# A change to a kernel

A Trainium2 kernel in Tile for eight cores. Each change is traced through the code before it is run; then its result is given, and at the end why.

## The inputs

From the reference program:

~~~python
kernel_name = 'mk_sandwich_d1_jaxref_r4_da72ca'
_drawn_inputs = setup_float32
def setup_float32(seed: int=0):
    np.random.seed(seed)
    _w = jnp.asarray
    def _L0_attn_setup():
        import jax, jax.numpy as jnp
        import numpy as np
        DIM = 256
        DIM_HEAD = 64
        HEADS = DIM // DIM_HEAD
        B, N = (2, 512)
        LN_EPS = 1e-05
        RMS_EPS = 1e-08
        def _rmsnorm(x, gamma):
            d = x.shape[-1]
            norm = jnp.linalg.norm(x, axis=-1, keepdims=True) * d ** (-0.5)
            return x / jnp.maximum(norm, RMS_EPS) * gamma
        def _layernorm(x, gamma, beta):
            mu = jnp.mean(x, axis=-1, keepdims=True)
            var = jnp.var(x, axis=-1, keepdims=True)
            return (x - mu) * jax.lax.rsqrt(var + LN_EPS) * gamma + beta
        key = jax.random.key(0)
        ks = jax.random.split(key, 8)
        s = DIM ** (-0.5)
        return {'x': jax.random.normal(ks[0], (B, N, DIM), dtype=jnp.float32), 'ln_gamma': jnp.ones((DIM,), jnp.float32), 'ln_beta': jnp.zeros((DIM,), jnp.float32), 'q_gamma': jnp.ones((DIM_HEAD,), jnp.float32), 'k_gamma': jnp.ones((DIM_HEAD,), jnp.float32), 'w_q': jax.random.normal(ks[1], (DIM, DIM), jnp.float32) * s, 'w_k': jax.random.normal(ks[2], (DIM, DIM), jnp.float32) * s, 'w_v': jax.random.normal(ks[3], (DIM, DIM), jnp.float32) * s, 'w_o': jax.random.normal(ks[4], (DIM, DIM), jnp.float32) * s, 'b_o': jnp.zeros((DIM,), jnp.float32)}
    _L0_attn_in = _L0_attn_setup()
    def _L0_ffn_setup():
        import jax, jax.numpy as jnp
        import numpy as np
        B, S, H, E = (2, 2048, 256, 8)
        SCALE = 0.5
        key = jax.random.key(0)
        k1, k2 = jax.random.split(key)
        x = jax.random.normal(k1, (B, S, H), dtype=jnp.float32)
        gate_w = jax.random.normal(k2, (E, H), dtype=jnp.float32) * 0.02
        coeff = SCALE * (1.0 + 0.05 * jnp.arange(E, dtype=jnp.float32))
        expert_w = coeff[:, None, None] * jnp.eye(H, dtype=jnp.float32)
        return {'x': x, 'gate_w': gate_w, 'expert_w': expert_w}
    _L0_ffn_in = _L0_ffn_setup()
    _d = {'L0_attn_x': _L0_attn_in['x'], 'L0_attn_ln_gamma': _L0_attn_in['ln_gamma'], 'L0_attn_ln_beta': _L0_attn_in['ln_beta'], 'L0_attn_q_gamma': _L0_attn_in['q_gamma'], 'L0_attn_k_gamma': _L0_attn_in['k_gamma'], 'L0_attn_w_q': _L0_attn_in['w_q'], 'L0_attn_w_k': _L0_attn_in['w_k'], 'L0_attn_w_v': _L0_attn_in['w_v'], 'L0_attn_w_o': _L0_attn_in['w_o'], 'L0_attn_b_o': _L0_attn_in['b_o'], 'L0_ffn_gate_w': _L0_ffn_in['gate_w'], 'L0_ffn_expert_w': _L0_ffn_in['expert_w']}
    _x0 = _d['L0_attn_x']
    _d['L0_attn_x'] = jax.random.normal(jax.random.fold_in(jax.random.key(0), 1), (2, 2048, 256), dtype=_x0.dtype)
    del _x0
    return _d
def setup_float32(seed=0):
    import zlib
    import numpy as np
    out = dict(_drawn_inputs(seed))
    spreads = {'L0_attn_ln_gamma': (1.0, 0.2),
     'L0_attn_ln_beta': (0.0, 0.1),
     'L0_attn_q_gamma': (1.0, 0.2),
     'L0_attn_k_gamma': (1.0, 0.2),
     'L0_attn_b_o': (0.0, 0.1)}
    factors = {}
    for name, (base, spread) in spreads.items():
        noise = np.random.default_rng([zlib.crc32(name.encode()), seed]).standard_normal(out[name].shape)
        drawn = base * np.exp(spread * noise) if base else spread * noise
        out[name] = jnp.asarray(drawn.astype(out[name].dtype))
    for name, factor in factors.items():
        out[name] = (out[name] * factor).astype(out[name].dtype)
    return out
def setup_inputs():
    return {k: jnp.asarray(v).astype(jnp.bfloat16) for k, v in setup_float32(0).items()}
~~~

## The kernel

This version passes the check below.

~~~python
import numpy as np
from concourse import mybir
import concourse.bass as bass
from concourse.libnrt import (
    PhysicalAddress,
    get_dma_mask_from_physical,
    logical_to_physical_core_id,
)
F32 = mybir.dt.float32
BF = mybir.dt.bfloat16
U32 = mybir.dt.uint32
AF = mybir.ActivationFunctionType
ALU = mybir.AluOpType
POOL = mybir.EngineType.Pool
SP = mybir.EngineType.SP
P = 128
EPS = 1e-5
NT = 4
NH = 4
DH = 64
VW = NH * (DH + 1)
NE = 8
def input_shard_spec():
    return {"L0_attn_x": ("core_a", ("core_b", "hbm"), None)}
def _engines(ps, pd, taken, want):
    free = get_dma_mask_from_physical(ps, pd) & ~taken
    mine = [e for e in range(16) if free >> e & 1][:want]
    assert len(mine) == want
    return sum(1 << e for e in mine)
def _constants():
    import ml_dtypes
    gsel = np.zeros((8, 4, P))
    for j in range(4):
        for hh in range(2):
            gsel[2 * j + hh, j, hh * 64:(hh + 1) * 64] = 1.0
    b = ml_dtypes.bfloat16
    return np.eye(P).astype(b), gsel.reshape(8, -1).astype(b)
def kernel(tc, ins, outs):
    nc = tc.nc
    x = ins["L0_attn_x"]
    out = outs[0]
    from contextlib import ExitStack
    with ExitStack() as es:
        sb = es.enter_context(tc.tile_pool(name="sb", bufs=1))
        wk = es.enter_context(tc.tile_pool(name="wk", bufs=2))
        ps = es.enter_context(tc.tile_pool(name="ps", bufs=1, space=bass.MemoryType.PSUM))
        KW = 2 * 256
        VC = 2 * VW
        def kvtile(name):
            return sb.tile([P, KW + VC], BF, name=name)
        def kview(t):
            return t[:, 0:KW].rearrange("p (m k) -> p m k", m=2)
        def vview(t):
            return t[:, KW:KW + VC].rearrange("p (t h d) -> p t h d", t=2, h=NH)
        own = [kvtile(f"own{c}") for c in range(2)]
        remote = [[kvtile(f"rem{c}{i}") for i in range(3)] for c in range(2)]
        G = [sb.tile([P, 8, 256], BF, name=f"G{i}") for i in range(NT)]
        x_sb = sb.tile([P, NT, 256], BF, name="x_sb")
        wqkv = sb.tile([P, 3, 2, 256], BF, name="wqkv")
        ident_t = sb.tile([P, P], BF, name="ident")
        ident = ident_t[:]
        gsel = sb.tile([P, 4, P], BF, name="gsel")
        sel = sb.tile([P, 4, P], BF, name="sel")
        e0_t = sb.tile([P, P], BF, name="e0")
        e0 = e0_t[:]
        iota = sb.tile([P, NE, P], BF, name="iota")
        gb = sb.tile([4, P], BF, name="gb")
        gbf = sb.tile([P, 4], F32, name="gbf")
        qkg = sb.tile([8, 2, DH], BF, name="qkg")
        wo = sb.tile([P, 2, 256], BF, name="wo")
        gw = sb.tile([P, 256], BF, name="gw")
        bo = sb.tile([P, 256], BF, name="bo")
        ew = sb.tile([P, NE, 2, 256], BF, name="ew")
        eps2 = sb.tile([P, 1], F32, name="eps2")
        eps1 = sb.tile([P, 1], F32, name="eps1")
        rn = sb.tile([P, 512], BF, name="rn")
        mhalf = sb.tile([P, 4], F32, name="mhalf")
        cen = sb.tile([P, 2, 256], BF, name="cen")
        xc = sb.tile([P, NT, 256], F32, name="xc")
        xv = x[0].rearrange("(t p) f -> p t f", p=P)
        id_np, gs_np = _constants()
        id_d = nc.inline_tensor(id_np, name="ident_tab")
        gs_d = nc.inline_tensor(gs_np, name="gsel_tab")
        def wview(n):
            return ins[n].rearrange("(o p) i -> p o i", p=P)
        nc.vector.memset(rn[:], 0.0)
        nc.scalar.preload_act_table_set("natural_log_exp_and_others")
        nc.vector.memset(gsel[:], 0.0)
        nc.vector.memset(eps2[:], EPS * EPS)
        nc.vector.memset(eps1[:], EPS)
        nc.vector.memset(gw[:], 0.0)
        nc.vector.memset(bo[:], 0.0)
        nc.sync.dma_start(out=x_sb[:, 0:2, :], in_=xv[:, 0:2, :])
        nc.scalar.dma_start(out=ident, in_=id_d[:, :])
        nc.sync.dma_start(out=wqkv[:, 0], in_=wview("L0_attn_w_q"))
        nc.scalar.dma_start(out=wqkv[:, 1], in_=wview("L0_attn_w_k"))
        nc.sync.dma_start(out=x_sb[:, 2:4, :], in_=xv[:, 2:4, :])
        nc.scalar.dma_start(out=gb[0:2, :], in_=ins["L0_attn_ln_gamma"].rearrange("(i p) -> i p", p=P))
        nc.scalar.dma_start(out=gb[2:4, :], in_=ins["L0_attn_ln_beta"].rearrange("(i p) -> i p", p=P))
        nc.sync.dma_start(out=wqkv[:, 2], in_=wview("L0_attn_w_v"))
        nc.sync.dma_start(out=gsel[0:8].rearrange("p j c -> p (j c)"), in_=gs_d[:, :])
        nc.sync.dma_start(out=qkg[:, 0, :], in_=ins["L0_attn_q_gamma"].rearrange("(o d) -> o d", o=1).to_broadcast([8, DH]))
        nc.sync.dma_start(out=qkg[:, 1, :], in_=ins["L0_attn_k_gamma"].rearrange("(o d) -> o d", o=1).to_broadcast([8, DH]))
        nc.sync.dma_start(out=wo[:], in_=wview("L0_attn_w_o"))
        nc.sync.dma_start(out=gw[0:8, :], in_=ins["L0_ffn_gate_w"][:, :])
        nc.sync.dma_start(out=bo[0:1, :], in_=ins["L0_attn_b_o"].rearrange("(o d) -> o d", o=1))
        ewv = ins["L0_ffn_expert_w"].rearrange("e (o p) h -> p e o h", p=P)
        nc.sync.dma_start(out=ew[:, 0:4], in_=ewv[:, 0:4])
        nc.sync.dma_start(out=ew[:, 4:8], in_=ewv[:, 4:8])
        cc = es.enter_context(tc.collective(
            replica_groups=[list(range(8))],
            shared_outs=[t[:] for t in remote[0] + remote[1] + G],
            sems=8 + 2 * NT))
        sem_kv, sem_kvs = [cc.sems[0:2], cc.sems[2:4]], [cc.sems[4:6], cc.sems[6:8]]
        sem_g, sem_gs = cc.sems[8:8 + NT], cc.sems[8 + NT:]
        es.enter_context(tc.manual_schedule(engines={
            mybir.EngineType.PE, mybir.EngineType.Activation, mybir.EngineType.DVE, POOL}))
        nc.gpsimd.memset(mhalf[:], -0.5)
        for e in range(NE):
            nc.gpsimd.memset(iota[:, e, :], float(e))
        nc.vector.memset(sel[:], 0.0)
        self_ = sel[:].rearrange("p j c -> p (j c)")
        for hh in range(2):
            nc.vector.memset(self_[hh * 64:(hh + 1) * 64, hh:512:130], 1.0)
        nc.vector.memset(e0, 0.0)
        nc.vector.memset(e0_t[0:1, :], 1.0)
        for t in own:
            nc.vector.memset(vview(t)[:, :, :, DH:DH + 1], 1.0)
        wu = ps.tile([P, 512], F32, name="wu", tag="m", bufs=3)
        def warm(n, tag):
            w_ = ps.tile([P, 512], F32, name="wu", tag=tag, bufs=3 if tag == "m" else 1)
            for _ in range(n):
                nc.tensor.matmul(w_[:], lhsT=ident, rhs=sel[:].rearrange("p j c -> p (j c)"), start=True, stop=True)
        for _ in range(9):
            nc.tensor.matmul(wu[:], lhsT=rn[:, 0:128], rhs=rn[:], start=True, stop=True)
        def mtile(dt=F32):
            n = 512 if dt == F32 else 1024
            return ps.tile([P, n], dt, name="m", tag="m", bufs=3)
        z = sb.tile([P, NT, 256], BF, name="z")
        xnT = sb.tile([P, 2, 512], BF, name="xnT")
        qT = sb.tile([P, 2, 512], BF, name="qT")
        wqkT = sb.tile([P, 2, 512], BF, name="wqkT")
        wvT = sb.tile([P, 2, 256], BF, name="wvT")
        mv = sb.tile([P, NT, 2], F32, name="mv")
        lv = sb.tile([P, NT], F32, name="lv")
        rs = sb.tile([P, NT], F32, name="rs")
        nc.vector.memset(cen[:], -1.0 / 256)
        def stats01(c):
            for t in (2 * c, 2 * c + 1):
                st = wk.tile([P, 6], F32, name="st")
                nc.vector.bn_stats(st[:], x_sb[:, t, :])
                nc.vector.bn_aggr(mv[:, t, :], st[:])
        def rstd0(c):
            s = slice(2 * c, 2 * c + 2)
            nc.scalar.activation(lv[:, s], mv[:, s, 1], AF.Ln, scale=1.0 + EPS, bias=eps2[:])
            nc.scalar.activation(rs[:, s], lv[:, s], AF.Exp, scale=-0.5)
        def zmul(c):
            for t in (2 * c, 2 * c + 1):
                nc.vector.tensor_scalar(z[:, t, :], x_sb[:, t, :], mv[:, t, 0:1], rs[:, t:t + 1],
                                        op0=ALU.subtract, op1=ALU.mult)
        def ztrans(c):
            tp = [mtile(BF) for _ in range(2)]
            for i in range(2):
                for d in range(2):
                    nc.tensor.transpose(tp[i][:, d * 128:(d + 1) * 128],
                                        z[:, 2 * c + d, i * 128:(i + 1) * 128], ident)
            return tp
        def chunk(c):
            return slice(c * 256, (c + 1) * 256)
        def proj1(c, w):
            o = ps.tile([P, 2, 256], F32, name="proj", tag="m" if w else "O", bufs=3 if w else 1)
            for j in range(2):
                for i in range(2):
                    nc.tensor.matmul(o[:, j, :], lhsT=wqkT[:, i, (2 * w + j) * 128:(2 * w + j + 1) * 128],
                                     rhs=xnT[:, i, chunk(c)], start=(i == 0), stop=(i == 1))
            return o
        def vproj(c):
            vv = mtile()
            for d in range(2):
                for i in range(2):
                    nc.tensor.matmul(vv[:, d * 256:(d + 1) * 256],
                                     lhsT=xnT[:, i, (2 * c + d) * 128:(2 * c + d + 1) * 128], rhs=wvT[:, i, :],
                                     start=(i == 0), stop=(i == 1))
            return vv
        def vevac(c, vv, eng):
            o = vview(own[c])[:, :, :, 0:DH]
            i_ = vv[:].rearrange("p (t h d) -> p t h d", t=2, h=NH)
            if eng == "act":
                nc.scalar.copy(o, i_)
            else:
                nc.vector.tensor_copy(o, i_)
        def selmm(sq):
            ss = mtile()
            for n, j in enumerate((2, 3, 0, 1)):
                nc.tensor.matmul(ss[:, 0:256], lhsT=sel[:, j, :], rhs=sq[:, j, :], start=(n == 0), stop=(n == 3))
            return ss
        def clamp(ss):
            sc = wk.tile([8, 256], F32, name="sc")
            nc.vector.tensor_scalar(sc[:], ss[0:8, 0:256], 64.0 * 1e-16, None, op0=ALU.max)
            return sc
        def rnorm(c, sc):
            ls = wk.tile([8, 256], F32, name="ls")
            nc.scalar.activation(ls[:], sc[:], AF.Ln)
            nc.scalar.activation(rn[0:8, chunk(c)], ls[:], AF.Exp, scale=-0.5)
        def gselmm(c):
            rep = ps.tile([P, 4, 256], F32, name="rep", tag="S", bufs=2)
            for j in (2, 3, 0, 1):
                nc.tensor.matmul(rep[:, j, :], lhsT=gsel[:, j, :], rhs=rn[:, chunk(c)], start=True, stop=True)
            return rep
        sqs, qks = {}, {}
        for c_ in range(2):
            sqs[c_] = wk.tile([P, 4, 256], BF, name="sq")
            qks[c_] = wk.tile([P, 4, 256], BF, name="qks")
        def square(c, w, o):
            nc.scalar.activation(sqs[c][:, 2 * w:2 * w + 2, :], o[:], AF.Square)
        def evac(c, w, o):
            nc.vector.tensor_copy(qks[c][:, 2 * w:2 * w + 2, :], o[:])
        def mults(c, qk, rep):
            nc.vector.tensor_tensor(kview(own[c]), qk[:, 2:4, :], rep[:, 2:4, :], op=ALU.mult)
            nc.vector.tensor_tensor(qT[:, :, chunk(c)], qk[:, 0:2, :], rep[:, 0:2, :], op=ALU.mult)
        def xnevac(c, tp):
            nc.scalar.activation(xnT[:, 0, chunk(c)], tp[0][:, 0:256], AF.Identity, scale=gbf[:, 0:1], bias=gbf[:, 2:3])
            nc.vector.tensor_scalar(xnT[:, 1, chunk(c)], tp[1][:, 0:256], gbf[:, 1:2], gbf[:, 3:4],
                                    op0=ALU.mult, op1=ALU.add)
        def wtrans(ws):
            pt = ps.tile([P, 2, 2, 128], BF, name="pt", tag="S" if ws < 2 else "O", bufs=2 if ws < 2 else 1)
            for i in range(2):
                for o in range(2):
                    nc.tensor.transpose(pt[:, i, o, :], wqkv[:, ws, o, i * 128:(i + 1) * 128], ident)
            return pt
        wT4 = wqkT[:].rearrange("p i (w c) -> p i w c", w=2)
        def fold(pt):
            return pt[:].rearrange("p i o k -> p i (o k)")
        for o in range(2):
            blk = cen[:, o, o * 128:(o + 1) * 128]
            nc.vector.tensor_tensor(blk, blk, ident, op=ALU.add)
        ptk, ptq = wtrans(1), wtrans(0)
        gbp = mtile(BF)
        nc.tensor.transpose(gbp[:, 0:4], gb[:], ident_t[0:4, 0:4])
        ptv = wtrans(2)
        stats01(0)
        rstd0(0)
        nc.scalar.copy(wT4[:, :, 1, :], fold(ptk))
        nc.vector.tensor_copy(gbf[:], gbp[:, 0:4])
        zmul(0)
        tp0 = ztrans(0)
        xnevac(0, tp0)
        warm(4, "m")
        nc.vector.tensor_copy(wT4[:, :, 0, :], fold(ptq))
        stats01(1)
        nc.scalar.copy(wvT[:], fold(ptv))
        k0 = proj1(0, 1)
        square(0, 1, k0)
        q0 = proj1(0, 0)
        square(0, 0, q0)
        gq8 = sb.tile([8, DH], F32, name="gq8")
        nc.gpsimd.tensor_tensor(gq8[:], qkg[:, 0, :], qkg[:, 1, :], op=ALU.mult)
        nc.gpsimd.tensor_scalar(gq8[:], gq8[:], 8.0, None, op0=ALU.mult)
        gsq = gsel[0:8, 0:2, :].rearrange("p j (h d) -> p (j h) d", h=2)
        nc.gpsimd.tensor_tensor(gsq, gsq, gq8[:].unsqueeze(1).to_broadcast([8, 4, DH]), op=ALU.mult)
        rstd0(1)
        evac(0, 1, k0)
        warm(2, "m")
        ss0 = selmm(sqs[0])
        evac(0, 0, q0)
        sc0 = clamp(ss0)
        vv0 = vproj(0)
        rnorm(0, sc0)
        zmul(1)
        tp1 = ztrans(1)
        xnevac(1, tp1)
        rep0 = gselmm(0)
        vevac(0, vv0, "act")
        mults(0, qks[0], rep0)
        k1 = proj1(1, 1)
        q1 = proj1(1, 0)
        square(1, 1, k1)
        square(1, 0, q1)
        evac(1, 1, k1)
        evac(1, 0, q1)
        def exchange(c):
            src, dst = own[c], remote[c]
            for arm in tc.SwitchCoreId([POOL], n=256):
                lg = arm.logical
                base4 = lg - lg % 4
                me = lg % 4
                ps_ = int(arm) % 128
                def transfer(d, taken, want, sem):
                    pd = logical_to_physical_core_id(base4 + (me ^ d), arm.node_id_4, trn_type="TRN2")
                    pa = PhysicalAddress.from_phys(pd)
                    return bass.RemoteDMATransfer(
                        dma_engine_mask=_engines(ps_, pd, taken, want), srcs=[src[:]],
                        dsts=[bass.Dst(dst[d - 1][:], rid=pa.rid, pnc=pa.pnc, write_sem=sem.sem)])
                cc.remote_dma_fused([transfer(1, 0, 16, sem_kv[c][0])], local_sem=sem_kvs[c][0])
                cc.remote_dma_fused([transfer(2, 0xff00, 8, sem_kv[c][1]), transfer(3, 0x00ff, 8, sem_kv[c][1])],
                                    local_sem=sem_kvs[c][1])
            cc.wait_inc(sem_kv[c][0], 16, acquire=[dst[0][:]])
            cc.wait_inc(sem_kv[c][1], 16, acquire=[d[:] for d in dst[1:]])
        loc = own
        rem = remote[0] + remote[1]
        own0, own1, (par0, *far0), (par1, *far1) = own[0], own[1], remote[0], remote[1]
        runs = [(0, [own0, par0]), (1, [own0, par0]), (0, [own1, par1] + far0), (1, [own1, par1]),
                (0, far1), (1, far0 + far1),
                (2, [own0, own1, par0, par1] + far0 + far1), (3, [own0, own1, par0, par1] + far0 + far1)]
        steps, seen = [], {}
        for t, chunks in runs:
            left = sum(len(c) for u, c in runs if u == t) - seen.get(t, 0) - len(chunks)
            for n, kv in enumerate(chunks):
                end = None
                if n == len(chunks) - 1:
                    end = "final" if left == 0 else "add" if t in seen else "park"
                steps.append((t, kv, n == 0, end, t in seen))
            seen[t] = seen.get(t, 0) + len(chunks)
        oloc = [sb.tile([P, NH, DH + 1], F32, name=f"oloc{t}") for t in range(NT)]
        NS = len(steps)
        Sb, PPb, Ob = {}, {}, [None]
        def qk_mm(n):
            t, pair = steps[n][0:2]
            S = ps.tile([P, 2, 2, 2, 128], F32, name="S", tag="S", bufs=2)
            kt = kview(pair)
            for j in range(2):
                for m in range(2):
                    for r in range(2):
                        rows = slice(r * 64, (r + 1) * 64)
                        nc.tensor.matmul(S[:, r, j, m, :], lhsT=kt[rows, m, j * 128:(j + 1) * 128],
                                         rhs=qT[rows, m, t * 128:(t + 1) * 128], start=True, stop=True)
            Sb[n] = S
        def expo(n):
            pp = wk.tile([P, 2, 2, 2, 128], BF, name="pp", bufs=4)
            nc.scalar.activation(pp[:], Sb.pop(n)[:], AF.Exp)
            PPb[n] = pp
        def pv_mm(n):
            t, pair, first, end, parked = steps[n]
            pp = PPb.pop(n)
            if first:
                Ob[0] = ps.tile([P, 512], F32, name="O", tag="O")
            O = Ob[0]
            vt = vview(pair)
            for j in range(2):
                for h in range(NH):
                    nc.tensor.matmul(O[:, h * 65:(h + 1) * 65], lhsT=pp[:, h % 2, j, h // 2, :],
                                     rhs=vt[:, j, h, :], start=(first and j == 0 and h == 0),
                                     stop=(end is not None and j == 1 and h == 3), skip_group_check=True)
            Ov = O[:, 0:VW].rearrange("p (h d) -> p h d", h=NH)
            if end == "park":
                nc.vector.tensor_copy(oloc[t][:], Ov)
            elif end == "add":
                nc.vector.tensor_tensor(oloc[t][:], oloc[t][:], Ov, op=ALU.add)
            elif end == "final":
                g = ffn(t, O, oloc[t] if parked else None)
                bg.append([next(g) + 1, g, t])
        woT = sb.tile([P, 2, 256], BF, name="woT")
        ewT = sb.tile([P, NE, 2, 256], BF, name="ewT")
        gwT = sb.tile([P, 2, 8], BF, name="gwT")
        def prep():
            st = wk.tile([1, 6], F32, name="bst")
            nc.vector.bn_stats(st[:], bo[0:1, :])
            bmv = wk.tile([1, 2], F32, name="bmv")
            nc.vector.bn_aggr(bmv[:], st[:])
            nc.vector.tensor_scalar(bo[0:1, :], bo[0:1, :], bmv[:, 0:1], None, op0=ALU.subtract)
            tp = mtile(BF)
            for i in range(2):
                nc.tensor.transpose(tp[:, i * 128:(i + 1) * 128], gw[:, i * 128:(i + 1) * 128], ident)
            nc.vector.tensor_copy(gwT[:], tp[:, 0:256].rearrange("p (i k) -> p i k", i=2)[:, :, 0:8])
            yield 1
            tp = mtile()
            for i in range(2):
                for o in range(2):
                    nc.tensor.matmul(tp[:, i * 256:(i + 1) * 256], lhsT=wo[:, o, i * 128:(i + 1) * 128], rhs=cen[:, o, :],
                                     start=(o == 0), stop=(o == 1))
            nc.vector.tensor_copy(woT[:], tp[:].rearrange("p (i k) -> p i k", i=2))
            yield 1
            for e in range(0, NE, 2):
                tp = mtile(BF)
                for d in range(2):
                    for i in range(2):
                        for o in range(2):
                            c = (d * 4 + i * 2 + o) * 128
                            nc.tensor.transpose(tp[:, c:c + 128], ew[:, e + d, o, i * 128:(i + 1) * 128], ident)
                for d in range(2):
                    nc.vector.tensor_copy(ewT[:, e + d], tp[:, d * 512:(d + 1) * 512].rearrange("p (i k) -> p i k", i=2))
                yield 1
        done = [False]
        gaps = [[2, 1, 1, 1, 1, 0, 2, 0, 1, 1, 1, 1, 1, 0, 2],
                [2, 1, 1, 1, 1, 0, 1, 0, 1, 99] + [9] * 5,
                [2, 1, 1, 1, 1, 0, 99] + [9] * 8,
                [9] * 15]
        def ffn(t, oa, ol):
            gap = iter(gaps[t])
            def cp(o, i):
                if done[0]:
                    nc.scalar.copy(o, i)
                else:
                    nc.vector.tensor_copy(o, i)
            def rstd(src, eps, name):
                r = wk.tile([P, 1], F32, name=name + "r")
                if done[0]:
                    junk = wk.tile([P, 256], BF, name="junk")
                    ss_ = wk.tile([P, 1], F32, name=name + "q")
                    nc.scalar.activation(junk[:], src, AF.Square, accum_out=ss_[:])
                    l = wk.tile([P, 1], F32, name=name + "l")
                    nc.scalar.activation(l[:], ss_[:], AF.Ln, scale=1.0 / 256, bias=eps1[:] if eps is None else eps)
                    nc.scalar.activation(r[:], l[:], AF.Exp, scale=-0.5)
                    return r
                st = wk.tile([P, 6], F32, name=name + "s")
                nc.vector.bn_stats(st[:], src)
                mv_ = wk.tile([P, 2], F32, name=name + "m")
                nc.vector.bn_aggr(mv_[:], st[:])
                v = wk.tile([P, 1], F32, name=name + "v")
                nc.vector.tensor_scalar(v[:], mv_[:, 1:2], EPS if eps is None else eps, None, op0=ALU.add)
                nc.gpsimd.tensor_tensor(r[:], v[:], mhalf[:, 0:1], op=ALU.pow)
                return r
            t2 = wk.tile([P, NH, DH + 1], F32, name="t2")
            oav = oa[:, 0:VW].rearrange("p (h d) -> p h d", h=NH)
            if ol is None:
                nc.vector.tensor_copy(t2[:], oav)
            else:
                nc.vector.tensor_tensor(t2[:], oav, ol[:], op=ALU.add)
            rec = wk.tile([P, NH, 1], F32, name="rec")
            nc.vector.reciprocal(rec[:], t2[:, :, DH:DH + 1])
            on = wk.tile([P, NH, DH], BF, name="on")
            nc.vector.tensor_tensor(on[:], t2[:, :, 0:DH], rec[:].to_broadcast([P, NH, DH]), op=ALU.mult)
            yield next(gap)
            tp = mtile(BF)
            onf = on[:].rearrange("p h d -> p (h d)")
            for i in range(2):
                nc.tensor.transpose(tp[:, i * 128:(i + 1) * 128], onf[:, i * 128:(i + 1) * 128], ident)
            oT = wk.tile([P, 2, 128], BF, name="oT")
            cp(oT[:], tp[:, 0:256].rearrange("p (i k) -> p i k", i=2))
            yield next(gap)
            y = mtile()
            nc.tensor.matmul(y[:, 0:256], lhsT=e0, rhs=bo[:], start=True, stop=False)
            for i in range(2):
                nc.tensor.matmul(y[:, 0:256], lhsT=oT[:, i, :], rhs=woT[:, i, :], start=False, stop=(i == 1))
            r1 = rstd(y[:, 0:256], None, "ya")
            yield next(gap)
            x2 = wk.tile([P, 256], BF, name="x2", bufs=4)
            nc.vector.scalar_tensor_tensor(x2[:], y[:, 0:256], r1[:], xc[:, t, :], op0=ALU.mult, op1=ALU.add)
            yield next(gap)
            tp = mtile(BF)
            for i in range(2):
                nc.tensor.transpose(tp[:, i * 128:(i + 1) * 128], x2[:, i * 128:(i + 1) * 128], ident)
            x2T = wk.tile([P, 2, 128], BF, name="x2T", bufs=3)
            cp(x2T[:], tp[:, 0:256].rearrange("p (i k) -> p i k", i=2))
            yield next(gap)
            sc = mtile()
            for i in range(2):
                nc.tensor.matmul(sc[:, 0:8], lhsT=x2T[:, i, :], rhs=gwT[:, i, :], start=(i == 0), stop=(i == 1))
            m8 = wk.tile([P, 8], F32, name="m8")
            nc.vector.max(m8[:], sc[:, 0:8])
            i8 = wk.tile([P, 8], U32, name="i8")
            nc.vector.max_index(i8[:], m8[:], sc[:, 0:8])
            ix = wk.tile([P, 1], BF, name="ix")
            nc.vector.tensor_copy(ix[:], i8[:, 0:1])
            yield next(gap)
            st = wk.tile([P, 6], F32, name="zs")
            nc.vector.bn_stats(st[:], x2[:])
            mv2 = wk.tile([P, 2], F32, name="zm")
            nc.vector.bn_aggr(mv2[:], st[:])
            we = wk.tile([P, 1], F32, name="we", bufs=4)
            nc.vector.tensor_scalar(we[:], mv2[:, 1:2], EPS, EPS, op0=ALU.add, op1=ALU.mult)
            yield next(gap)
            rp = mtile()
            nc.tensor.matmul(rp[:, 0:128], lhsT=ix[:].to_broadcast([P, P]), rhs=ident, start=True, stop=True)
            ir = wk.tile([P, 1, 128], BF, name="ir")
            cp(ir[:, 0, :], rp[:, 0:128])
            yield next(gap)
            oh = wk.tile([P, NE, 1, 128], BF, name="oh", bufs=3)
            mx = wk.tile([P, 2, NE, 128], BF, name="mx", bufs=3)
            for q in range(2):
                es_ = slice(q * 4, (q + 1) * 4)
                nc.vector.tensor_tensor(oh[:, es_, 0, :], ir[:].to_broadcast([P, 4, 128]), iota[:, es_, :], op=ALU.is_equal)
                for i in range(2):
                    eng = nc.gpsimd if i == 1 and q == 1 and not done[0] else nc.vector
                    eng.tensor_tensor(mx[:, i, es_, :], oh[:, es_, 0, :],
                                      x2T[:, i:i + 1, :].to_broadcast([P, 4, 128]), op=ALU.mult)
                yield next(gap)
            tag = (None, "O", "S", "S")[t]
            y = ps.tile([P, 512], F32, name="yt", tag=tag, bufs=2 if tag == "S" else 1) if done[0] else mtile()
            for i in range(2):
                nc.tensor.matmul(y[:, i * 128:(i + 1) * 128], lhsT=x2T[:, i, :], rhs=ident, start=(i == 0), stop=False,
                                 skip_group_check=True)
            for e in range(NE):
                for i in range(2):
                    nc.tensor.matmul(y[:, 0:256], lhsT=mx[:, i, e, :], rhs=ewT[:, e, i, :], start=False,
                                     stop=(e == NE - 1 and i == 1), skip_group_check=True)
                if e % 2 == 1 and e < NE - 1:
                    yield next(gap)
            yield next(gap)
            st = wk.tile([P, 6], F32, name="was")
            nc.vector.bn_stats(st[:], y[:, 0:256])
            mv3 = wk.tile([P, 2], F32, name="wam")
            nc.vector.bn_aggr(mv3[:], st[:])
            r3 = wk.tile([P, 1], F32, name="war")
            a = wk.tile([P, 256], F32, name="a", bufs=3)
            if done[0]:
                l = wk.tile([P, 1], F32, name="wal")
                nc.scalar.activation(l[:], mv3[:, 1:2], AF.Ln, bias=we[:])
                nc.scalar.activation(r3[:], l[:], AF.Exp, scale=-0.5)
                nc.gpsimd.tensor_scalar(a[:], x2[:], mv[:, t, 0:1], None, op0=ALU.add)
                u = wk.tile([P, 256], F32, name="u", bufs=3)
                if t == NT - 1:
                    nc.vector.tensor_scalar(u[:], y[:, 0:256], mv3[:, 0:1], None, op0=ALU.subtract)
                    yield next(gap)
                    nc.vector.scalar_tensor_tensor(G[t][:, 0, :], u[:], r3[:], a[:], op0=ALU.mult, op1=ALU.add)
                else:
                    nm = wk.tile([P, 1], F32, name="nm")
                    nc.vector.tensor_scalar(nm[:], mv3[:, 0:1], r3[:], -1.0, op0=ALU.mult, op1=ALU.mult)
                    nc.scalar.activation(u[:], y[:, 0:256], AF.Identity, scale=r3[:], bias=nm[:])
                    yield next(gap)
                    nc.vector.tensor_tensor(G[t][:, 0, :], u[:], a[:], op=ALU.add)
            else:
                v = wk.tile([P, 1], F32, name="wav")
                nc.vector.tensor_scalar(v[:], mv3[:, 1:2], we[:], None, op0=ALU.add)
                nc.gpsimd.tensor_tensor(r3[:], v[:], mhalf[:, 0:1], op=ALU.pow)
                mr = wk.tile([P, 1], F32, name="mr")
                nc.gpsimd.tensor_tensor(mr[:], mv3[:, 0:1], r3[:], op=ALU.mult)
                nc.gpsimd.tensor_tensor(mr[:], mv[:, t, 0:1], mr[:], op=ALU.subtract)
                yield next(gap)
                nc.vector.tensor_scalar(a[:], x2[:], mr[:], None, op0=ALU.add)
                nc.vector.scalar_tensor_tensor(G[t][:, 0, :], y[:, 0:256], r3[:], a[:], op0=ALU.mult, op1=ALU.add)
        def send(t):
            ov = out[:, :, :].flatten_outer_dims().rearrange("(r t p) f -> t p r f", r=8, t=NT)
            final = t == NT - 1
            if final:
                for c_ in range(2):
                    for d_ in range(2):
                        cc.wait_inc(sem_kvs[c_][d_], 16, acquire_for_writing=[own[c_][:]], block_collective=True)
            for arm in tc.SwitchCoreId([POOL, SP], n=256):
                lg = arm.logical
                me = lg % 8
                if me == 0:
                    cc.wait_inc(sem_g[t], 16 + 6 * 8, acquire=[G[t][:]])
                    nc.sync.dma_start(out=ov[t], in_=G[t][:])
                else:
                    pd = logical_to_physical_core_id(lg - me, arm.node_id_4, trn_type="TRN2")
                    ps_ = int(arm) % 128
                    pa = PhysicalAddress.from_phys(pd)
                    nq = 16 if me == 1 else 8
                    cc.remote_dma_fused([bass.RemoteDMATransfer(
                        dma_engine_mask=_engines(ps_, pd, 0, nq), srcs=[G[t][:, 0, :]],
                        dsts=[bass.Dst(G[t][:, me, :], rid=pa.rid, pnc=pa.pnc, write_sem=sem_g[t].sem)])],
                        local_sem=sem_gs[t])
                    if final:
                        for t_ in range(NT):
                            cc.wait_inc(sem_gs[t_], nq, acquire_for_writing=[G[t_][:, 0, :]], block_collective=True)
        bg = []
        def pump():
            for it in list(bg):
                it[0] -= 1
                while it[0] == 0:
                    it[0] = next(it[1], None)
                if it[0] is None:
                    bg.remove(it)
                    if it[2] is not None:
                        send(it[2])
        exchange(0)
        qk_mm(0)
        expo(0)
        ss1 = selmm(sqs[1])
        sc1 = clamp(ss1)
        vv1 = vproj(1)
        qk_mm(1)
        rnorm(1, sc1)
        expo(1)
        rep1 = gselmm(1)
        mults(1, qks[1], rep1)
        vevac(1, vv1, "dve")
        exchange(1)
        for t in range(NT):
            nc.gpsimd.tensor_scalar(xc[:, t, :], x_sb[:, t, :], mv[:, t, 0:1], None, op0=ALU.subtract)
        pv_mm(0)
        bg.append([1, prep(), None])
        for n in range(2, NS):
            if n == 2:
                qk_mm(2)
            expo(n)
            if n + 1 < NS:
                qk_mm(n + 1)
            pv_mm(n - 1)
            pump()
        done[0] = True
        pv_mm(NS - 1)
        left = {it[2]: it[1] for it in bg}
        for t in (2, 1, 2, 3, 3, 1, 2, 1, 3, 3, 1, 3, 2, 1, 3, 2, 3, 2, 3, 3, 2, 3, 1, 3, 3, 3, 2, 2, 3, 3):
            if next(left[t], None) is None:
                send(t)
~~~

## The check

Each version is built for the chip and then run in the instruction-level simulator with its race detector on. The run must end, and the outputs must be finite and agree with the reference within bounds. A version can fail by a data race, a semaphore race, a deadlock, NaN or inf, wrong values, a read of memory that it has not written, or a refusal by the build. The simulator fills memory that was never written with NaN and refuses most reads of bytes that still belong to an earlier tile. Tile gives a tile its slot at its first write; tiles of one tag take their slots in the order in which the code first writes them, while other ready work may be reordered; a deadlock over slots is found when the kernel is built.

## Change 1, to the kernel above

~~~diff
--- before.py
+++ after.py
@@ -20,6 +20,7 @@
 DH = 64
 VW = NH * (DH + 1)
 NE = 8
+SMAX = 60.0
 def input_shard_spec():
     return {"L0_attn_x": ("core_a", ("core_b", "hbm"), None)}
 def _engines(ps, pd, taken, want):
@@ -55,6 +56,7 @@
         own = [kvtile(f"own{c}") for c in range(2)]
         remote = [[kvtile(f"rem{c}{i}") for i in range(3)] for c in range(2)]
         G = [sb.tile([P, 8, 256], BF, name=f"G{i}") for i in range(NT)]
+        G2 = sb.tile([P, 8, NT, 256], BF, name="Gx")
         x_sb = sb.tile([P, NT, 256], BF, name="x_sb")
         wqkv = sb.tile([P, 3, 2, 256], BF, name="wqkv")
         ident_t = sb.tile([P, P], BF, name="ident")
@@ -109,10 +111,11 @@
         nc.sync.dma_start(out=ew[:, 4:8], in_=ewv[:, 4:8])
         cc = es.enter_context(tc.collective(
             replica_groups=[list(range(8))],
-            shared_outs=[t[:] for t in remote[0] + remote[1] + G],
-            sems=8 + 2 * NT))
+            shared_outs=[t[:] for t in remote[0] + remote[1] + G + [G2]],
+            sems=10 + 2 * NT))
         sem_kv, sem_kvs = [cc.sems[0:2], cc.sems[2:4]], [cc.sems[4:6], cc.sems[6:8]]
-        sem_g, sem_gs = cc.sems[8:8 + NT], cc.sems[8 + NT:]
+        sem_g, sem_gs = cc.sems[8:8 + NT], cc.sems[8 + NT:8 + 2 * NT]
+        sem_g2, sem_gs2 = cc.sems[8 + 2 * NT:]
         es.enter_context(tc.manual_schedule(engines={
             mybir.EngineType.PE, mybir.EngineType.Activation, mybir.EngineType.DVE, POOL}))
         nc.gpsimd.memset(mhalf[:], -0.5)
@@ -361,6 +364,7 @@
             tp = mtile(BF)
             for i in range(2):
                 nc.tensor.transpose(tp[:, i * 128:(i + 1) * 128], gw[:, i * 128:(i + 1) * 128], ident)
+            bound()
             nc.vector.tensor_copy(gwT[:], tp[:, 0:256].rearrange("p (i k) -> p i k", i=2)[:, :, 0:8])
             yield 1
             tp = mtile()
@@ -380,12 +384,20 @@
                 for d in range(2):
                     nc.vector.tensor_copy(ewT[:, e + d], tp[:, d * 512:(d + 1) * 512].rearrange("p (i k) -> p i k", i=2))
                 yield 1
+        g2_ = sb.tile([8, DH], F32, name="gg2")
+        gm8 = sb.tile([8, 8], F32, name="gm8")
+        safe_t = sb.tile([8, 1], mybir.dt.int32, name="safe")
+        def bound():
+            nc.vector.tensor_tensor(g2_[:], gq8[:], gq8[:], op=ALU.mult)
+            nc.vector.max(gm8[:], g2_[:])
+            nc.vector.tensor_scalar(safe_t[:], gm8[:, 0:1], SMAX * SMAX, None, op0=ALU.is_le)
         done = [False]
         gaps = [[2, 1, 1, 1, 1, 0, 2, 0, 1, 1, 1, 1, 1, 0, 2],
                 [2, 1, 1, 1, 1, 0, 1, 0, 1, 99] + [9] * 5,
                 [2, 1, 1, 1, 1, 0, 99] + [9] * 8,
                 [9] * 15]
-        def ffn(t, oa, ol):
+        def ffn(t, oa, ol, dst=None):
+            dst = G[t][:, 0, :] if dst is None else dst
             gap = iter(gaps[t])
             def cp(o, i):
                 if done[0]:
@@ -476,7 +488,7 @@
                                       x2T[:, i:i + 1, :].to_broadcast([P, 4, 128]), op=ALU.mult)
                 yield next(gap)
             tag = (None, "O", "S", "S")[t]
-            y = ps.tile([P, 512], F32, name="yt", tag=tag, bufs=2 if tag == "S" else 1) if done[0] else mtile()
+            y = ps.tile([P, 512], F32, name="yt", tag=tag, bufs=2 if tag == "S" else 1) if done[0] and tag else mtile()
             for i in range(2):
                 nc.tensor.matmul(y[:, i * 128:(i + 1) * 128], lhsT=x2T[:, i, :], rhs=ident, start=(i == 0), stop=False,
                                  skip_group_check=True)
@@ -502,13 +514,13 @@
                 if t == NT - 1:
                     nc.vector.tensor_scalar(u[:], y[:, 0:256], mv3[:, 0:1], None, op0=ALU.subtract)
                     yield next(gap)
-                    nc.vector.scalar_tensor_tensor(G[t][:, 0, :], u[:], r3[:], a[:], op0=ALU.mult, op1=ALU.add)
+                    nc.vector.scalar_tensor_tensor(dst, u[:], r3[:], a[:], op0=ALU.mult, op1=ALU.add)
                 else:
                     nm = wk.tile([P, 1], F32, name="nm")
                     nc.vector.tensor_scalar(nm[:], mv3[:, 0:1], r3[:], -1.0, op0=ALU.mult, op1=ALU.mult)
                     nc.scalar.activation(u[:], y[:, 0:256], AF.Identity, scale=r3[:], bias=nm[:])
                     yield next(gap)
-                    nc.vector.tensor_tensor(G[t][:, 0, :], u[:], a[:], op=ALU.add)
+                    nc.vector.tensor_tensor(dst, u[:], a[:], op=ALU.add)
             else:
                 v = wk.tile([P, 1], F32, name="wav")
                 nc.vector.tensor_scalar(v[:], mv3[:, 1:2], we[:], None, op0=ALU.add)
@@ -518,7 +530,7 @@
                 nc.gpsimd.tensor_tensor(mr[:], mv[:, t, 0:1], mr[:], op=ALU.subtract)
                 yield next(gap)
                 nc.vector.tensor_scalar(a[:], x2[:], mr[:], None, op0=ALU.add)
-                nc.vector.scalar_tensor_tensor(G[t][:, 0, :], y[:, 0:256], r3[:], a[:], op0=ALU.mult, op1=ALU.add)
+                nc.vector.scalar_tensor_tensor(dst, y[:, 0:256], r3[:], a[:], op0=ALU.mult, op1=ALU.add)
         def send(t):
             ov = out[:, :, :].flatten_outer_dims().rearrange("(r t p) f -> t p r f", r=8, t=NT)
             final = t == NT - 1
@@ -581,7 +593,63 @@
             pump()
         done[0] = True
         pv_mm(NS - 1)
+        safe = nc.values_load(safe_t[0:1, 0:1], min_val=0, max_val=1)
         left = {it[2]: it[1] for it in bg}
         for t in (2, 1, 2, 3, 3, 1, 2, 1, 3, 3, 1, 3, 2, 1, 3, 2, 3, 2, 3, 3, 2, 3, 1, 3, 3, 3, 2, 2, 3, 3):
             if next(left[t], None) is None:
                 send(t)
+        def exact(t):
+            kvs = own + rem
+            O = ps.tile([P, 512], F32, name="O", tag="O")
+            def scores(n, rows, m):
+                S = mtile()
+                for d in range(2):
+                    nc.tensor.matmul(S[:, d * 256:(d + 1) * 256], lhsT=qT[rows, m, t * 128:(t + 1) * 128],
+                                     rhs=kview(kvs[n + d])[rows, m, :], start=True, stop=True)
+                return S
+            for h in range(NH):
+                rows, m = slice(h % 2 * 64, h % 2 * 64 + 64), h // 2
+                xm = wk.tile([P, 4], F32, name="xm")
+                for n in range(0, 8, 2):
+                    S = scores(n, rows, m)
+                    nc.vector.tensor_reduce(xm[:, n // 2:n // 2 + 1], S[:], axis=mybir.AxisListType.X, op=ALU.max)
+                nb = wk.tile([P, 1], F32, name="nb")
+                nc.vector.tensor_reduce(nb[:], xm[:], axis=mybir.AxisListType.X, op=ALU.max)
+                nc.vector.tensor_scalar(nb[:], nb[:], -1.0, None, op0=ALU.mult)
+                for n in range(0, 8, 2):
+                    S = scores(n, rows, m)
+                    pr = wk.tile([P, 512], BF, name="pr")
+                    nc.scalar.activation(pr[:], S[:], AF.Exp, bias=nb[:])
+                    tp = mtile(BF)
+                    for j in range(4):
+                        nc.tensor.transpose(tp[:, j * 128:(j + 1) * 128], pr[:, j * 128:(j + 1) * 128], ident)
+                    pT = wk.tile([P, 4, 128], BF, name="pT")
+                    nc.vector.tensor_copy(pT[:], tp[:, 0:512].rearrange("p (j q) -> p j q", j=4))
+                    for j in range(4):
+                        nc.tensor.matmul(O[:, h * 65:(h + 1) * 65], lhsT=pT[:, j, :],
+                                         rhs=vview(kvs[n + j // 2])[:, j % 2, h, :],
+                                         start=(h == 0 and n == 0 and j == 0), stop=(h == NH - 1 and n == 6 and j == 3),
+                                         skip_group_check=True)
+            for _ in ffn(t, O, None, G2[:, 0, t, :]):
+                pass
+        with tc.If(safe < 1):
+            for t in range(NT):
+                exact(t)
+            ov = out[:, :, :].flatten_outer_dims().rearrange("(r t p) f -> t p r f", r=8, t=NT)
+            for arm in tc.SwitchCoreId([POOL, SP], n=256):
+                lg = arm.logical
+                me = lg % 8
+                if me == 0:
+                    cc.wait_inc(sem_g2, 16 + 6 * 8, acquire=[G2[:]])
+                    for t in range(NT):
+                        nc.sync.dma_start(out=ov[t], in_=G2[:, :, t, :])
+                else:
+                    pd = logical_to_physical_core_id(lg - me, arm.node_id_4, trn_type="TRN2")
+                    ps_ = int(arm) % 128
+                    pa = PhysicalAddress.from_phys(pd)
+                    nq = 16 if me == 1 else 8
+                    cc.remote_dma_fused([bass.RemoteDMATransfer(
+                        dma_engine_mask=_engines(ps_, pd, 0, nq), srcs=[G2[:, 0]],
+                        dsts=[bass.Dst(G2[:, me], rid=pa.rid, pnc=pa.pnc, write_sem=sem_g2.sem)])],
+                        local_sem=sem_gs2)
+                    cc.wait_inc(sem_gs2, nq, acquire_for_writing=[G2[:, 0]], block_collective=True)
~~~

### Trace

1. Hunks in order.
 - `SMAX = 60.0`: a Python constant.
 - `G2`: new SBUF tile `[P, 8, NT, 256]` BF, 16 KiB per partition.
 - `cc`: `shared_outs` gains `G2`; `sems` goes from 16 to 18; `sem_gs` gets an end index; `sem_g2, sem_gs2` are new.
 - `prep`: a call of `bound()` between the `gw` transposes and the `gwT` copy.
 - `bound`: tiles `gg2`, `gm8`, `safe`, and three DVE instructions.
 - `ffn`: a parameter `dst` replaces `G[t][:, 0, :]` in three writes; the `y` allocation gains `and tag`.
 - Tail: `values_load` before the drain loop, then `exact`, then a `tc.If(safe < 1)` holding four `exact` calls and a gather of `G2`.

2. Semaphore slices. Before, `cc.sems[8 + NT:]` was 12..15. Now `cc.sems[8 + NT:8 + 2 * NT]` is 12:16, the same four. `cc.sems[8 + 2 * NT:]` is 16:18, two entries, so the unpacking fits. No index is shared with `sem_kv` (0..3), `sem_kvs` (4..7) or `sem_g` (8..11). Closed.

3. Space. In bytes per partition the large `sb` tiles are: `own` 4128, `remote` 12384, `G` 16384, weights and their transposes about 24 K, `xc` 4096, `oloc` 4160, with activations and tables about 20 K; roughly 85 K. The `wk` pool (`mx` 12288, `pp` 8192, `oh` 6144, `sq` and `qks` 8192, `a` and `u` 6144, others) is near 55 K. The change adds 16384 for `G2`, 2048 for `pr`, 2048 for `pT` and some small tiles. The total is near 165 K against about 208 KiB usable by the Trainium skill's SBUF page. Closed, with a wide margin. PSUM gains no tag: "m" 3 banks, "O" 1, "S" 2 slots of two banks, eight in all, as before.

4. `bound()`. Is its closure bound before use? `prep` is a generator; its body first runs in `pump()` at n=2, after `def bound()` and its three tiles exist. `gq8` is written on Pool by two instructions (`qkg` product, then times 8.0) ahead of that, under the same name. DVE reads it as `gq8[:]` twice, both inputs starting at partition 0, so no quadrant mismatch arises. `nc.vector.max` takes 64 elements and gives 8, descending, as the router's `m8` use relies on. `tensor_scalar` compares `gm8[:, 0:1]` with 3600 and writes int32 0 or 1. All eight rows are equal because `qkg` was loaded with `to_broadcast([8, DH])`. The transposed `tp` stays live a little longer, and its copy still follows. Closed.

5. What value does `safe` take? `gq8` is 8 · q_gamma · k_gamma. Each gamma is exp(0.2·n), so a product is exp of a normal of spread about 0.28. Over 64 products the largest is about 2 to 2.5, making |gq8| about 16 to 20, and the square at most about 400. Reaching 60 would need a product of 7.5, log 2.01, over seven spreads. So `safe` is 1 on every core and `safe < 1` is false: the block is built but not entered. All eight cores have the same gammas, so no core diverges.

6. `values_load(safe_t[0:1, 0:1], min_val=0, max_val=1)`. Are the bytes written first? `bound()` runs in the first `pump()`; the load comes after `pv_mm(NS - 1)`. Tile tracks the read after write on `safe_t`. The value is 0 or 1, inside the stated range. It sits in program order ahead of the drain on the manually scheduled engines; it waits only on a DVE write from many steps earlier, whose inputs do not depend on later work. No cycle. Closed.

7. Path without the branch. `ffn(t, O, oloc...)` is called from `pv_mm` with `dst=None`, so `dst` becomes `G[t][:, 0, :]`, the old target. In `y`, t=0 with `done[0]` set would have had tag None; tiles 1 to 3 have string tags and keep "O", "S", "S". The drain list has no 0, so `ffn(0)` finishes before `done`, via `mtile()` as before. Main-path results are unchanged.

8. The branch must still build. Does `ffn` run out of `gap`? Yields: six up to `ix`, one after `we`, one after `ir`, two in the q loop (10), three at e=1,3,5 (13), one after the expert loop (14), one in the tail (15). Each `gaps[t]` has 15 entries: `gaps[1]` 10+5, `gaps[2]` 7+8. No early end.

9. Slots in the branch. First trip, `exact(0)`: `O` takes tag "O", one buffer. Its last earlier holder is `y` of t=1, whose readers (`bn_stats` and the `AF.Identity` activation) are traced in the drain. `scores` writes one "m" tile, read by one reduce or one Exp; then `tp` takes another. At most two or three of the three are live and each has its reader next, so reuse never waits on a later instruction. In `ffn(1, O, ...)`, `y` wants tag "O" while `oa` held it: `t2` has copied `oa` out first, and PE's `y` comes after transposes that depend on that copy. Tiles 2 and 3 use "S", freed earlier. No slot cycle.

10. Operands of the branch. `lhsT=qT[rows, m, ...]` and `kview(...)[rows, m, :]` both start at partition 0 or 64; N=256 twice fills one bank. The second `start=True` clears bits but keeps data, which the Trainium skill's PSUM page states, and neither half accumulates. `O` uses one `start` at h=0, n=0, j=0; the later heads find clear bits in disjoint columns and overwrite. The last trip h=3, n=6, j=3 stops it. The transposes write BF into a BF tile. Reduces and Exp read PSUM on DVE and ACT; no Pool instruction reads PSUM, since with `done[0]` set the Pool `a` reads `x2` and `mv`. `nb` is written by DVE before use as bias. Legal.

11. Data kept for the branch: `own`, `remote`, `qT`, `xc`, `woT`, `ewT`, `mv` are `bufs=1` tiles not rewritten after their setup. The final `send` takes `acquire_for_writing=[own[c_][:]]` but writes nothing there. Closed.

12. Gather in the branch. Core 0 waits for 16 + 48 = 64: one sender with mask width 16 and six with 8, the arithmetic of `sem_g`. `G2[:, 0]` is contiguous, matching `G2[:, me]`. Could a second write to `out` race with the first? Both are on SP and to the same DRAM tensor under Tile's tracking, and the branch is not entered here. When it is skipped, `sem_g2` is neither incremented nor awaited on any core, so no wait is left unmet. How the collective's closing code treats a `block_collective` wait inside a `tc.If`, and whether `tc.If` is accepted inside `tc.manual_schedule`, are not in the printed lines.

13. Weighing. No fault followed from a step. The executed additions are three small DVE instructions and a register load, both ordered by Tile after their writers. The riskiest new access is the conditional collective on `G2`; the line that closes it for these inputs is `with tc.If(safe < 1):` with `safe` = 1 on all cores. What remains is a possible refusal of that construct by the builder. The forecast is a pass.

Verdict before the run: it passes the check (chance of passing: 73 in 100).

### Result

The version passed the check.

## Why change 1 passed

A near version deadlocked:

~~~text
concourse.bass_interp.DeadlockException: Deadlock detected!
Tile G2_115 (needed by I-160, InstRemoteDMABroadcastHostgenTriggerAnt from kernel.py::112) is waiting for a slot of tag 'G2' (without tag= or offset=, a tile's tag is its name) of pool 'sb' (bufs=1); all of that tag's slots are held by G2_113.
If the tiles on a line above must be live at the same time, raise bufs= for their tag or give some of them another tag.
Core 0, ins I-335, BassTileSwitchBlock from kernel.py::286 deadlocked waiting for instruction I-160, InstRemoteDMABroadcastHostgenTriggerAnt from kernel.py::112 to start in instruction I-335
[cut]
~~~

From that version to this one:

~~~diff
--- before.py
+++ after.py
@@ -57,5 +57,5 @@
         remote = [[kvtile(f"rem{c}{i}") for i in range(3)] for c in range(2)]
         G = [sb.tile([P, 8, 256], BF, name=f"G{i}") for i in range(NT)]
-        G2 = sb.tile([P, 8, NT, 256], BF, name="G2")
+        G2 = sb.tile([P, 8, NT, 256], BF, name="Gx")
         x_sb = sb.tile([P, NT, 256], BF, name="x_sb")
         wqkv = sb.tile([P, 3, 2, 256], BF, name="wqkv")
~~~

Two SBUF tiles must be live together under separate slots. Pool `sb` has `bufs=1`, and the message states the deciding rule: without `tag=`, a tile's tag is its name. The kernel already makes `name=f"G{i}"` for four tiles, so `G[2]` carries tag `G2`. The new tile is the Python variable `G2` but is named `"Gx"`, so it has its own slot.

The near version differs only in `name="G2"`. There the new tile shared the single slot of `G[2]`. The message shows G2_115 waiting for a slot of tag 'G2' held by G2_113, needed by I-160, a remote DMA trigger. The tile numbers fit the order of the code (`G2_113`, then one more tile, then `G2_115`), and `G[2]` is the only other `sb` tile of that name, so G2_113 is `G[2]`. Both tiles stand in `shared_outs=... + G + [G2]`, and `G[2]` is still needed by `send(2)`, so neither can give up the slot.

With `Gx` nothing collides. The other new names `gg2`, `gm8` and `safe` repeat no `sb` name either.

On a chip. No chip run of this version is shown, and a pass in the simulator leaves that open.

The trace in hindsight. The forecast held, but the trace never compared the new tile's name with the existing ones, so the risk that broke the near version was left unexamined. Step 1 lists `G2` by its variable, step 3 counts its 16384 bytes, and step 9's "No slot cycle" covers only PSUM tags. One claim in step 12 is false. Steps 5, 7 and 8 recount correctly: 15 yields, and 32 steps with `ffn(0)` finishing before `done`. Steps 12 and 13 left open the builder's handling of a collective and `block_collective` wait inside `tc.If`; the build and pass settle that it is accepted. Step 12 says that on the skipped path `sem_g2` is neither incremented nor awaited. In fact the join after the `tc.If` pads the skipped path up to the count announced in the block, and the end of the kernel waits for every announced count. Its conclusion that no wait is left unmet still holds, but because of that padding, which step 13's list of executed additions leaves out. The branch's values stay not run, since `safe` is 1 by step 5.

To carry over. When a change adds a tile with `name=` and without `tag=` to a `bufs=1` pool, expand every f-string name in that pool and check that the new name equals none of them; the Python variable's name then does not matter.
